# A change to a kernel

A Trainium2 kernel in raw Bass. Each change is traced through the code before it is run; then its result is given, and at the end why.

## The inputs

From the reference program:

~~~python
kernel_name = 'mk_adaln_ffn_d1_seqx_r8_59e4d1'
~~~

The reference program's inputs, by name, type and shape:

~~~text
x: float32 [16, 128, 256]
cond_2048: float32 [16, 256]
L0_cond_ada_w: float32 [256, 1536]
L0_cond_ada_b: float32 [1536]
L0_cond_qkv_w: float32 [256, 6144]
L0_cond_qkv_b: float32 [6144]
L0_cond_out_w: float32 [2048, 256]
L0_cond_out_b: float32 [256]
L0_cond_ffn_w1: float32 [256, 1024]
L0_cond_ffn_b1: float32 [1024]
L0_cond_ffn_w2: float32 [1024, 256]
L0_cond_ffn_b2: float32 [256]
L0_ffn_attn_norm_w: float32 [256]
L0_ffn_q_w: float32 [2048, 256]
L0_ffn_k_w: float32 [512, 256]
L0_ffn_v_w: float32 [512, 256]
L0_ffn_o_w: float32 [256, 2048]
L0_ffn_q_norm_w: float32 [128]
L0_ffn_k_norm_w: float32 [128]
L0_ffn_ffn_norm_w: float32 [256]
L0_ffn_gate_w: float32 [8, 256]
L0_ffn_wg: float32 [8, 176, 256]
L0_ffn_wu: float32 [8, 176, 256]
L0_ffn_wd: float32 [8, 256, 176]
~~~

## The kernel

This version passes the check below. Parts that the changes do not touch are left out, as marked.

~~~python
import concourse.bass as bass
from concourse import mybir
from contextlib import ExitStack
F32 = mybir.dt.float32
F32R = mybir.dt.float32r
BF16 = mybir.dt.bfloat16
I32 = mybir.dt.int32
U32 = mybir.dt.uint32
ALU = mybir.AluOpType
ACT = mybir.ActivationFunctionType
X = mybir.AxisListType.X
B, T, D = 16, 128, 256
P = 128
KD = D // P
GB = 4
NG = B // GB
GT = GB * T
H, DH = 16, 128
# ... lines 19 to 22 left out
E, I = 8, 176
IC = I // 2
CH = 8
BA = 12
K0 = 2 * (BA - GB) - (E - 1)
K1 = 2 * BA - (E - 1) - K0
NT = 2 * B + E - 1
K2 = NT - K0 - K1
T1, T2 = K0, K0 + K1
A_DONE = 2 * BA + E - 1
# ... lines 33 to 35 left out
SCALE = DH ** -0.5
EPS = 1e-6
KB = 1024
def program(nc, ins, out):
    ctx = ExitStack()
    with ctx:
# ... lines 42 to 53 left out
        def sem(name):
            return ctx.enter_context(nc.semaphore(name))
        xres = sb("xres", [P, B, D])
        act_t = sb("act_t", [P, KD, B * T])
        cur_hi = sb("cur_hi", [P, KD, GT], F32R)
        cur_lo = sb("cur_lo", [P, KD, GT], F32R)
# ... lines 60 to 63 left out
        ada_t = sb("ada_t", [P, 4, KD, B])
        ada_bt = sb("ada_bt", [P, 12])
        bqkv = sb("bqkv", [P, 3, H])
        b1 = sb("b1", [P, NF])
        norm_w = sb("norm_w", [P, 2, KD])
        bn = sb("bn", [P, GB, 6])
# ... lines 70 to 80 left out
        WORK = W + 128 * KB
# ... lines 82 to 98 left out
        cond_t = sb("cond_t", [P, KD, B], at=WORK + 30 * KB)
# ... lines 100 to 152 left out
        early = place["act_t"][0]
# ... lines 154 to 157 left out
        h_t = sb("h_t", [P, KD, GT], at=early)
# ... lines 159 to 163 left out
        etile = sb("etile", [P, NT], at=W + 25 * KB + 256)
        goal = sb("goal", [P, 12], U32, at=W + 25 * KB + 512)
        e16 = sb("e16", [P, E], at=W + 25 * KB + 576)
        first = sb("first", [P, 3 * E], at=W + 25 * KB + 608)
# ... lines 168 to 178 left out
        before = sb("before", [P, E, E], at=W + 27 * KB + 256)
# ... lines 180 to 190 left out
        weight = sb("weight", [P, 2, B], at=W + 31 * KB + 768)
        tile_f = sb("tile_f", [P, K2], at=W + 31 * KB + 896)
        tile_e = sb("tile_e", [P, NT], I32, at=W + 27 * KB + 768)
        e_base = sb("e_base", [P, E], at=W + 30 * KB + 896)
        acc = sb("acc", [P, E], at=W + 30 * KB + 928)
        base_i = sb("base_i", [P, NT], I32, at=W + 26 * KB)
# ... lines 197 to 199 left out
        match = sb("match", [P, 2, BA, E], at=place["gt"][0])
# ... lines 201 to 208 left out
        xt_hi = sb("xt_hi", [P, 2, KD * P], F32R, at=place["cur_hi"][0])
        xt_lo = sb("xt_lo", [P, 2, KD * P], F32R, at=place["cur_hi"][0] + 2 * KB)
        ht = sb("ht", [IC, 2, 2 * P], at=place["cur_lo"][0])
# ... lines 212 to 214 left out
        got_t = sb("got_t", [P, B, 2, D], at=W + 80 * KB)
        x0 = sb("x0", [P, B, D], at=W2 + 16 * KB)
        bank = [ctx.enter_context(nc.psum_tensor(f"bank{i}", [P, 512], F32)) for i in range(8)]
        xs_dram = nc.dram_tensor("token_scratch", (ROWS, DW), F32).ap()
        y_dram = nc.dram_tensor("expert_scratch", (B * 2 * T, D), F32).ap()
# ... lines 220 to 225 stand in the diff
        PAIR = 48
        RING0 = (PAIR - 16, PAIR, PAIR, PAIR)
        d_scratch = sem("d_scratch")
        d_gate = sem("d_gate")
        d_wq, d_wkv, d_oproj, d_rope = sem("d_wq"), sem("d_wkv"), sem("d_oproj"), sem("d_rope")
        d_w3 = [sem(f"d_w3{k}") for k in range(KD)]
        d_wd, d_router = sem("d_wd"), sem("d_router")
        d_send = [sem(f"d_send{c}") for c in range(3)]
        SENT = 16 * 2 * GB
# ... lines 235 to 241 stand in the diff
        w_lo1p = sem("w_lo1p")
        def lo1(c, i):
            return (w_lo1p, 3 * c + i + 1) if c < 2 else (w_lo1, 3 * (c - 2) + i + 1)
        w_hi2, w_lo2 = sem("w_hi2"), sem("w_lo2")
        n_bn, n_st, n_ve, n_rs, n_xn, n_tp, n_ev = (
# ... lines 247 to 252 stand in the diff
            sem(f"a_{x}") for x in ("q", "k", "v", "mx", "ex", "ri", "pn", "pt", "oh", "ol"))
        r_gb, r_b, r_mul, r_x = sem("r_gb"), sem("r_b"), sem("r_mul"), sem("r_x")
        f_up, f_dp, f_g, f_h, f_l = (sem(f"f_{x}") for x in ("up", "dp", "g", "h", "l"))
        w_ohi3, w_olo3 = sem("w_ohi3"), sem("w_olo3")
        w_hi3, w_lo3, g_tab = sem("w_hi3"), sem("w_lo3"), sem("g_tab")
        g_kp, g_vp, g_qp, g_tp, g_qtp, g_op, g_pvp, g_ktp, g_sp = (
            sem(f"g_{x}") for x in ("kp", "vp", "qp", "tp", "qtp", "op", "pvp", "ktp", "sp"))
        g_ex, g_ksq, g_sq, g_ph, g_vh, g_qt, g_oh, g_kt = (
            sem(f"g_{x}") for x in ("ex", "ksq", "sq", "ph", "vh", "qt", "oh", "kt"))
        g_x, g_mx, g_nb, g_kb, g_qb, g_ks, g_kr, g_ss, g_ri, g_ol = (
            sem(f"g_{x}") for x in ("x", "mx", "nb", "kb", "qb", "ks", "kr", "ss", "ri", "ol"))
        g_ka, g_rk, g_kv, g_qr, g_rq, g_qv, g_pn = (
            sem(f"g_{x}") for x in ("ka", "rk", "kv", "qr", "rq", "qv", "pn"))
        w_hi4, w_lo4 = sem("w_hi4"), sem("w_lo4")
        e_xp, e_xh, e_xl, e_gu, e_sg, e_h, e_hp, e_hh, e_dp, e_o = (
            sem(f"e_{x}") for x in ("xp", "xh", "xl", "gu", "sg", "h", "hp", "hh", "dp", "o"))
        t_lg, t_ex, t_v0, t_v, t_cb = (
            sem(f"t_{x}") for x in ("lg", "ex", "v0", "v", "cb"))
# ... lines 271 to 276 stand in the diff
        S_PLACE = [s + GS for s in S_PLACE0]
        S_LIST = (S_PLACE[1] + L0, S_PLACE[2] + L1, S_PLACE[3] + L2)
        S_WEIGHT, S_WEIGHT1 = S_LIST[2] + 3, S_LIST[2] + 6
        sent = [(d_send[0], SENT), (d_send[0], 2 * SENT), (d_send[1], SENT), (d_send[2], SENT)]
# ... lines 281 to 304 left out
        def attention2(step, expert=None):
            for u in range(4 * GB):
                step(Step(0, u, True))
            for g in range(1, NG):
                for u in range(4 * GB):
                    step(Step(g, u, False))
            for u in DRAIN:
# ... lines 312 to 317 stand in the diff
        def pair_part(c, i):
            hs, cs = slice(2 * c, 2 * c + 2), slice(2 * DH * c, 2 * DH * (c + 1))
            if i == 0:
                return [w[:, hs].rearrange("p h c k d -> p (h c k d)") for w in (wqk_lo, wqk_raw, wqk_hi)]
# ... lines 322 to 329 left out
        def _(sp):
            def load_x(g):
                sp.dma_start(xres[:, g * GB:(g + 1) * GB, :],
                             ins["x"][g * GB:(g + 1) * GB].rearrange("b t d -> t b d")).then_inc(d_x[g], 16)
            def load_pair(c):
                hs, cs = slice(2 * c, 2 * c + 2), slice(2 * DH * c, 2 * DH * (c + 1))
# ... lines 336 to 346 stand in the diff
            load_x(1)
            for c in range(2, H // 2):
                load_pair(c)
            sp.dma_start(b1[:], ins["b1"]).then_inc(d_small, 16)
            sp.dma_start(norm_w[:], ins["norm_w"]).then_inc(d_small, 16)
            sp.dma_start(obias[:], ins["out_b"].partition_broadcast(P)).then_inc(d_small, 16)
            for g in range(2, NG):
                load_x(g)
# ... lines 355 to 357 left out
            sp.wait_ge(n_tp, 2 * NG)
            sp.dma_start(gate[:], gates_dram[0:GB, 0, :].partition_broadcast(P)).then_inc(d_gate, 16)
            for g in range(1, NG):
                sp.wait_ge(n_tp, 2 * (NG + g))
                sp.dma_start(gate[:], gates_dram[bass.ds(g * GB, GB), 0, :].partition_broadcast(P)).then_inc(d_gate, 16)
            sp.wait_ge(a_kp, 3 * H + 8)
            sp.dma_start(w1_raw[:], ins["w1"]).then_inc(d_w1, 16)
            sp.dma_start(w2_raw[:], ins["w2"]).then_inc(d_w2, 16)
            sp.wait_ge(a_vp, NG * H)
            sp.dma_start(wkv_raw[:], ins["wkv"]).then_inc(d_wkv, 16)
            sp.dma_start(wq_raw[:], ins["wq"]).then_inc(d_wq, 16)
            sp.wait_ge(a_op, NG * H)
            sp.dma_start(wo2_raw[:], ins["wo2"]).then_inc(d_oproj, 16)
            sp.dma_start(rope[:], ins["qk_norm"].partition_broadcast(P)).then_inc(d_rope, 16)
            sp.dma_start(cos_sin[:], ins["cos_sin"]).then_inc(d_rope, 16)
            sp.wait_ge(r_b, BIASED)
            sp.dma_start(obias[:], ins["b2"].partition_broadcast(P)).then_inc(d_small, 16)
            sp.wait_ge(n_tp, 2 * (2 * NG))
            sp.dma_start(gate[:], gates_dram[0:GB, 1, :].partition_broadcast(P)).then_inc(d_gate, 16)
            for g in range(1, NG):
                sp.wait_ge(n_tp, 2 * (2 * NG + g))
                sp.dma_start(gate[:], gates_dram[bass.ds(g * GB, GB), 1, :].partition_broadcast(P)).then_inc(d_gate, 16)
            sp.wait_ge(f_up, NG * NF)
            sp.wait_ge(f_dp, NG * NF)
            sp.dma_start(w3_raw[0][:], ins["w3"][0]).then_inc(d_w3[0], 16)
            sp.dma_start(rw[:], ins["rw"]).then_inc(d_router, 16)
            sp.dma_start(w_row[:], ins["w_row"].partition_broadcast(P)).then_inc(d_router, 16)
# ... lines 385 to 387 left out
            sp.wait_ge(c_lo, KD * 3 * NG)
            sp.dma_start(w3_raw[1][:], ins["w3"][1]).then_inc(d_w3[1], 16)
            def load_tile(i):
                if i == 0:
                    sp.wait_ge(g_vp, B)
                    sp.wait_ge(s_v, S_LIST[0])
                    sp.wait_ge(*sent[1])
                if i == T1:
                    sp.wait_ge(s_v, S_LIST[1])
                    sp.wait_ge(*sent[2])
                if i == T2:
                    sp.wait_ge(s_v, S_LIST[2])
# ... lines 400 to 404 left out
                sp.dma_start(xs[:, i % NX], xs_dram[bass.ds(at, P)]).then_inc(d_ring[i % NX], 16)
            def load_result(b):
                if b == 0:
                    sp.wait_ge(g_op, NG * 4 * GB)
                if b in (0, BA):
                    last = (A_DONE if b == 0 else NT) - 1
                    for s in range(NO):
                        sp.wait_ge(d_eo[s], 16 * ((last - s) // NO + 1))
# ... lines 413 to 419 stand in the diff
                    sp.wait_ge(g_sp, NG * 4 * GB)
                    sp.wait_ge(g_pvp, NG * 4 * GB)
                sp.dma_start(x0[:, g * GB:(g + 1) * GB],
                             ins["x"][g * GB:(g + 1) * GB].rearrange("b t d -> t b d")).then_inc(d_x[g], 16)
# ... lines 424 to 427 left out
            sp.dma_start(wd[:], ins["wd"]).then_inc(d_wd, 16)
            for i in range(NX - 1, NT):
                load_tile(i)
                if i in (12, 15, 18, 21):
# ... lines 432 to 442 stand in the diff
        def _(pool):
            nc.gpsimd.memset(neg_half[:], -0.5).then_inc(consts, 1)
            nc.gpsimd.memset(ident[:], 0.0).then_inc(consts, 1)
# ... lines 446 to 449 left out
            def norm(n, rms=False):
                pool.wait_ge(n_st, n + 1)
                nc.gpsimd.tensor_tensor(vare[:], mv[:, :, 1], eps[:, 0:GB], ALU.add).then_inc(n_ve, 1)
                if rms:
                    nc.gpsimd.tensor_tensor(mean2[:], mv[:, :, 0], mv[:, :, 0], ALU.mult).then_inc(n_m2, 1)
# ... lines 455 to 461 left out
            for c, i in ((c, i) for c in range(2) for i in range(3)):
                lo, raw, hi = pair_part(c, i)
                if c == 0 and i == 1:
                    pool.wait_ge(c_lo, KD)
                pool.wait_ge(w_hi1, 3 * c + i + 1)
                nc.gpsimd.tensor_tensor(lo, raw, hi.bitcast(F32), ALU.subtract).then_inc(w_lo1p, 1)
            def sequence_bias(g, b):
                pool.wait_ge(d_small, 16 * 3)
                pool.wait_ge(d_gate, 16 * (g + 1))
                if b > 0:
                    pool.wait_ge(r_b, GB * g + b)
                nc.gpsimd.tensor_tensor(gb1[:], gate[:, b], obias[:], ALU.mult).then_inc(r_gb, 1)
                xs = xres[:, bass.ds(g * GB + b, 1), :].rearrange("p a d -> p (a d)")
                pool.wait_ge(r_gb, GB * g + b + 1)
                nc.gpsimd.tensor_tensor(xs, xs, gb1[:], ALU.add).then_inc(r_b, 1)
            def gated_bias(g):
                pool.wait_ge(d_small, 16 * 4)
                pool.wait_ge(d_gate, 16 * (NG + g + 1))
                if g > 0:
                    pool.wait_ge(r_b, BIASED + g)
                nc.gpsimd.tensor_tensor(gb2[:], gate[:], obias[:].unsqueeze(1).broadcast_to([P, GB, D]),
                                        ALU.mult).then_inc(r_gb, 1)
            def add_bias(g):
                pool.wait_ge(r_gb, BIASED + g + 1)
                xg = xres[:, g * GB:(g + 1) * GB]
                nc.gpsimd.tensor_tensor(xg, xg, gb2[:], ALU.add).then_inc(r_b, 1)
            def normalise(n, h):
                pool.wait_ge(a_ri, n + 1)
                nc.gpsimd.tensor_tensor(p1[:, h % 2], p1[:, h % 2],
                                        rinv[:, h % 2].unsqueeze(2).broadcast_to([P, GB, T]),
                                        ALU.mult).then_inc(a_pn, 1)
            def attention1(g, first):
                for h in range(H):
# ... lines 495 to 504 left out
                    if g == NG - 1 and h == 12:
                        pool.wait_ge(w_hi2, 1)
                        nc.gpsimd.tensor_tensor(w1_lo[:, 0:NF // 2], w1_raw[:, 0:NF // 2],
                                                w1_hi[:, 0:NF // 2].bitcast(F32), ALU.subtract).then_inc(w_lo2, 1)
# ... lines 509 to 522 left out
            def send(r, j):
                b, k = j // 2, j % 2
                if j == 0:
                    if r == 0:
                        pool.wait_ge(d_scratch, 32)
                    pool.wait_ge(s_v, S_PLACE[r])
# ... lines 529 to 546 left out
            def step(s):
# ... lines 548 to 563 left out
                if s.live(3):
                    pool.wait_ge(g_ri, n - 2)
                    nc.gpsimd.tensor_tensor(p2[:, (s.u - 3) % 2], p2[:, (s.u - 3) % 2],
                                            rinv[:, (s.u - 3) % 2].unsqueeze(2).broadcast_to([P, REP, T]),
                                            ALU.mult).then_inc(g_pn, 1)
# ... lines 569 to 587 left out
                if s.g == NG - 1 and W31_STEP <= s.u < W31_STEP + 4:
                    for t in (2 * (s.u - W31_STEP), 2 * (s.u - W31_STEP) + 1):
                        pool.wait_ge(w_hi4, E + t + 1)
                        nc.gpsimd.tensor_tensor(w3_lo[1][:, t], w3_raw[1][:, t], w3_hi[1][:, t].bitcast(F32),
                                                ALU.subtract).then_inc(w_lo4p, 1)
# ... lines 593 to 611 left out
            def add_input(g):
                pool.wait_ge(d_x[g], 32)
                if g == 0:
                    pool.wait_ge(g_x, B)
                if g == NG - 1:
# ... lines 617 to 622 stand in the diff
            attention2(step, expert)
            for i in range(FIRST, NT + 3):
                if i == 9 - TILES:
                    for j in range(2 * GB):
                        send(NG - 1, j)
# ... lines 628 to 633 stand in the diff
                act.wait_ge(t_v0, 2 * r + 2)
                nc.scalar.activation(probs[:], probs[:], ACT.Exp).then_inc(t_ex, 1)
            def cur_ahead(g, k):
                act.wait_ge(n_ev, 2 * (NG + g + 2))
                nc.scalar.activation(ffn_in[(g + 1) % 2][0][:, k], act_t[:, k, bass.ds((g + 1) % NG * GT, GT)],
                                     ACT.Copy).then_inc(c_hi, 1)
            def cur(c, g):
                for k in range(KD):
                    nc.scalar.activation(cur_hi[:, k], act_t[:, k, bass.ds(g * GT, GT)], ACT.Copy).then_inc(c_hi, 1)
            def split_pair(c):
# ... lines 644 to 646 left out
                else:
                    act.wait_ge(d_ring[c], PAIR)
                if c == 4:
                    act.wait_ge(ada_p, 2)
                    act.wait_ge(ada_s, 9)
# ... lines 652 to 672 stand in the diff
                if not isinstance(n, int) or n >= 2:
                    act.wait_ge(a_tp, n - 1)
                for b in range(GB):
                    last = nc.scalar.activation(p1[:, h % 2, b], bank[3][:, b * T:(b + 1) * T], ACT.Exp,
                                                bias=nmax[:, h % 2, b:b + 1], accum_out=rsum[:, h % 2, b:b + 1])
                last.then_inc(a_ex, 1)
            def o_hi(n, h):
# ... lines 680 to 682 left out
                nc.scalar.activation(o1_hi[:, h % 2], bank[5][:], ACT.Identity,
                                     bias=bqkv[:, 2, h:h + 1]).then_inc(a_oh, 1)
            def attention1(g, first):
                for h in range(H):
                    n = g * H + h
                    if h == 0 and not first:
                        act.wait_ge(n_ev, 2 * (g + 1))
# ... lines 690 to 696 left out
                    nc.scalar.activation(q1[:, h % 2], bank[0][:], ACT.Identity, scale=SCALE,
                                         bias=bqkv[:, 0, h:h + 1]).then_inc(a_q, 1)
# ... lines 699 to 705 left out
                    nc.scalar.activation(v1[:, h // 2 % 2, h % 2 * 2:h % 2 * 2 + 2],
                                         bank[2][:].rearrange("p (b d) -> p b d", b=2), ACT.Copy).then_inc(a_v, 1)
# ... lines 708 to 711 left out
            def split2(weights, half):
# ... lines 713 to 716 left out
                nc.scalar.activation(hi[:, fs], raw[:, fs], ACT.Copy).then_inc(w_hi2, 1)
# ... lines 718 to 722 left out
            def split3(c):
                act.wait_ge(d_wkv, 16)
                nc.scalar.activation(wkv_hi[:, :, bass.ds(c * 256, 256)], wkv_raw[:, :, bass.ds(c * 256, 256)],
                                     ACT.Copy).then_inc(w_hi3, 1)
                act.wait_ge(d_wq, 16)
                nc.scalar.activation(wq_hi[:, :, bass.ds(c * 512, 512)], wq_raw[:, :, bass.ds(c * 512, 512)],
                                     ACT.Copy).then_inc(w_hi3, 1)
            def split_out(c):
                act.wait_ge(d_oproj, 16)
                nc.scalar.activation(wo2_hi[:, bass.ds(c * 4, 4)], wo2_raw[:, bass.ds(c * 4, 4)],
                                     ACT.Copy).then_inc(w_ohi3, 1)
            n = NG * H
            act.wait_ge(n_ev, 2 * (NG + 1))
# ... lines 736 to 741 left out
            def h_round(m, f, first):
# ... lines 743 to 745 left out
                nc.scalar.activation(h_hi[:, f % 2], hf[:, f % 2], ACT.Copy).then_inc(f_h, 1)
# ... lines 747 to 773 left out
            def step(s):
                n, new_seq = s.n, s.new() and s.kv == 0
                if s.u == 0:
                    if not s.first:
                        act.wait_ge(n_ev, 2 * (2 * NG + s.g + 1))
# ... lines 779 to 783 left out
                if s.live(3):
# ... lines 785 to 787 left out
                    for j in range(REP):
                        last = nc.scalar.activation(p2[:, (s.u - 3) % 2, j], bank[3][:, j * T:(j + 1) * T], ACT.Exp,
                                                    scale=rq[:, (s.u - 3) % 4, j:j + 1],
# ... lines 791 to 793 left out
                if new_seq:
# ... lines 795 to 797 left out
                    nc.scalar.activation(ksq[:], bank[1][:], ACT.Square, scale=SCALE).then_inc(g_ksq, 1)
                if s.new():
# ... lines 800 to 802 left out
                    nc.scalar.activation(sq[:], bank[0][:], ACT.Square, scale=SCALE).then_inc(g_sq, 1)
                if s.u == 12 and not s.first:
                    router_exp(s.g - 1)
                if s.live(5):
# ... lines 807 to 809 left out
                    nc.scalar.activation(o2_hi[:], bank[6][:], ACT.Copy).then_inc(g_oh, 1)
                if s.live(1):
# ... lines 812 to 814 left out
                    nc.scalar.activation(q_t[:, (s.u - 1) % 2], bank[4][:], ACT.Copy).then_inc(g_qt, 1)
                if s.live(4):
# ... lines 817 to 819 left out
                    nc.scalar.activation(pt2[:], bank[5][:], ACT.Copy).then_inc(g_ph, 1)
                if new_seq:
# ... lines 822 to 826 left out
                    nc.scalar.activation(v2[:, s.b % 2], bank[2][:], ACT.Copy).then_inc(g_vh, 1)
                if s.new() and s.kv == 1:
# ... lines 829 to 831 left out
                    nc.scalar.activation(k_t[:, s.b % 2], bank[1][:], ACT.Copy).then_inc(g_kt, 1)
                if s.first and s.u == 3:
                    split_out(NG - 1)
                if s.first and W3_STEP <= s.u < W3_STEP + E:
                    act.wait_ge(d_w3[0], 16)
                    nc.scalar.activation(w3_hi[0][:, s.u - W3_STEP], w3_raw[0][:, s.u - W3_STEP], ACT.Copy).then_inc(w_hi4, 1)
                if s.g == NG - 1 and W31_STEP <= s.u < W31_STEP + 4:
                    act.wait_ge(d_w3[1], 16)
                    for t in (2 * (s.u - W31_STEP), 2 * (s.u - W31_STEP) + 1):
                        nc.scalar.activation(w3_hi[1][:, t], w3_raw[1][:, t], ACT.Copy).then_inc(w_hi4, 1)
# ... lines 842 to 845 left out
            def x_hi(i):
# ... lines 847 to 849 left out
                nc.scalar.activation(xt_hi[:, i % 2], bank[0][:, 0:D], ACT.Copy).then_inc(e_xh, 1)
# ... lines 851 to 855 left out
            def h_out(i):
# ... lines 857 to 859 left out
                nc.scalar.activation(ht[:, i % 2], bank[3][0:IC, 0:D], ACT.Copy).then_inc(e_hh, 1)
            def expert_out(i):
                act.wait_ge(e_dp, i + 1)
                if i == 0:
                    act.wait_ge(g_qr, NG * 4 * GB)
                    act.wait_ge(g_ss, NG * 4 * GB)
# ... lines 866 to 871 stand in the diff
            def expert(i):
                if i == 7 - TILES:
                    row_half(4 * NG - 1, 1, bank[7])
                if i < NT:
# ... lines 876 to 878 left out
                if 0 <= i - 1 < NT:
# ... lines 880 to 882 left out
                if 0 <= i - 2 < NT:
                    h_out(i - 2)
                if 0 <= i - 3 < NT:
                    expert_out(i - 3)
# ... lines 887 to 892 stand in the diff
                for b in range(GB):
                    last = nc.vector.bn_stats(bn[:, b], xres[:, bass.ds(g * GB + b, 1), :].rearrange("p a d -> p (a d)"))
                last.then_inc(n_bn, 1)
            def norm_sums():
                for b in range(GB):
                    last = nc.vector.bn_aggr(mv[:, b], bn[:, b])
                last.then_inc(n_st, 1)
            def norm_apply(n, g):
                dve.wait_ge(n_rs, n + 1)
                for b in range(GB):
                    last = nc.vector.tensor_scalar(xn[:, b], xres[:, bass.ds(g * GB + b, 1), :].rearrange("p a d -> p (a d)"),
                                                   mv[:, b, 0:1], rstd[:, b:b + 1], ALU.subtract, ALU.mult)
                last.then_inc(n_xn, 1)
            def norm_apply_rms(n, g):
                dve.wait_ge(n_rs, n + 1)
                for b in range(GB):
                    last = nc.vector.tensor_scalar(xn[:, b], xres[:, bass.ds(g * GB + b, 1), :].rearrange("p a d -> p (a d)"),
                                                   rstd[:, b:b + 1], None, ALU.mult)
                last.then_inc(n_xn, 1)
            def norm_rows(n, g):
                dve.wait_ge(n_rs, n + 1)
                dve.wait_ge(d_router, 32)
                for b in range(GB):
                    last = nc.vector.scalar_tensor_tensor(
                        out=rows[:, b, 0:D], in0=xres[:, bass.ds(g * GB + b, 1), :].rearrange("p a d -> p (a d)"),
                        scalar=rstd[:, b:b + 1], in1=w_row[:], op0=ALU.mult, op1=ALU.mult)
                last.then_inc(n_xn, 1)
            def rows_turned(n, g, k, src):
                dve.wait_ge(n_tp, 2 * n + k + 1)
                nc.vector.tensor_copy(h_t[:, k], src[:]).then_inc(n_ev, 1)
            def norm_weight(n, g, k, kind, src):
                dve.wait_ge(n_tp, 2 * n + k + 1)
                nc.vector.tensor_scalar(span(act_t, k, g), src[:], norm_w[:, kind, k:k + 1], None,
                                        ALU.mult).then_inc(n_ev, 1)
            def norm_ada(n, g, k, kind, src):
                dve.wait_ge(n_tp, 2 * n + k + 1)
                for b in range(GB):
                    last = nc.vector.tensor_scalar(span(act_t, k, g, b, 1), src[:, b * T:(b + 1) * T],
                                                   ada_t[:, 2 * kind + 1, k, bass.ds(g * GB + b, 1)],
                                                   ada_t[:, 2 * kind, k, bass.ds(g * GB + b, 1)], ALU.mult, ALU.add)
                last.then_inc(n_ev, 1)
            def routing_part(r, part, src=None):
                p = probs[:]
                wide = [P, GB, E]
                if part == 0:
# ... lines 938 to 941 left out
                    nc.vector.tensor_tensor(p, lg, r4[:, 0].unsqueeze(2).broadcast_to(wide), ALU.subtract).then_inc(t_v0, 1)
# ... lines 943 to 949 left out
                if part == 1:
# ... lines 951 to 955 left out
                    inc(nc.vector.tensor_tensor(p, p, r4[:, 2].unsqueeze(2).broadcast_to(wide), ALU.mult))
# ... lines 957 to 977 left out
                if part == 4:
# ... lines 979 to 988 left out
                    nc.vector.tensor_tensor(comb[:, bass.ds(r * GB, GB), :], p, r4[:, 1].unsqueeze(2).broadcast_to(wide),
                                            ALU.mult).then_inc(t_cb, 1)
            def place_rows(r, part):
                sl, tw = slot[:, r * GB:(r + 1) * GB], two[:, :, r * GB:(r + 1) * GB]
                done = [S_PLACE0[r] + part]
                def after():
                    dve.wait_ge(s_v, done[0])
                def inc(i):
                    done[0] += 1
                    i.then_inc(s_v, 1)
# ... lines 999 to 1021 left out
            def list_steps(p):
# ... lines 1023 to 1026 left out
                def after():
                    dve.wait_ge(s_v, done[0])
                def inc(i):
                    done[0] += 1
                    i.then_inc(s_v, 1)
# ... lines 1032 to 1083 left out
                def addresses():
                    after()
                    inc(nc.vector.tensor_tensor(
                        ah[:], ps[:], end[:, 0:m - 1].unsqueeze(1).broadcast_to([P, k, m - 1]), ALU.mult))
# ... lines 1088 to 1093 left out
                    inc(nc.vector.tensor_scalar(base_i[:, at:at + k], tile_f[:, 0:k], float(P), None, ALU.mult))
                def consumed():
                    if p < 2:
                        inc(nc.vector.tensor_scalar(full[:], skip[:, 0:E], -1.0, float(k), ALU.mult, ALU.add))
# ... lines 1098 to 1104 left out
            def weights(b0, n, after, inc):
# ... lines 1106 to 1110 left out
                inc(nc.vector.tensor_tensor(
                    mt, mt, comb[:, b0:b0 + n].unsqueeze(1).broadcast_to([P, 2, n, E]), ALU.mult))
                after()
                inc(nc.vector.tensor_reduce(weight[:, :, b0:b0 + n], mt, X, ALU.add))
            def seq_weights(b0, n, s0):
                done = [s0]
                def after():
                    dve.wait_ge(s_v, done[0])
                def inc(i):
                    done[0] += 1
                    i.then_inc(s_v, 1)
                after()
                weights(b0, n, after, inc)
            def cur_rest_ahead(g, k):
                hi, lo = ffn_in[(g + 1) % 2]
                dve.wait_ge(c_hi, KD * (NG + g + 1) + k + 1)
                nc.vector.tensor_tensor(lo[:, k], act_t[:, k, bass.ds((g + 1) % NG * GT, GT)], hi[:, k].bitcast(F32),
                                        ALU.subtract).then_inc(c_lo, 1)
            def cur_rest(c, g):
                for k in range(KD):
                    dve.wait_ge(c_hi, KD * c + k + 1)
                    nc.vector.tensor_tensor(cur_lo[:, k], act_t[:, k, bass.ds(g * GT, GT)], cur_hi[:, k].bitcast(F32),
                                            ALU.subtract).then_inc(c_lo, 1)
            def residual_scale(r, j):
# ... lines 1135 to 1138 left out
                nc.vector.tensor_tensor(gate[:, 2 * j:2 * j + 2], bank[6 + j][:].rearrange("p (b d) -> p b d", b=2),
                                        gate[:, 2 * j:2 * j + 2], ALU.mult).then_inc(r_mul, 1)
            def residual_add(r, g):
                if r >= NG:
                    dve.wait_ge(r_b, BIASED + r - NG + 1)
                for j in range(2):
                    xs = xres[:, bass.ds(g * GB + 2 * j, 2), :]
                    dve.wait_ge(r_mul, 2 * r + j + 1)
                    nc.vector.tensor_tensor(xs, xs, gate[:, 2 * j:2 * j + 2], ALU.add).then_inc(r_x, 1)
            def ada_vectors(chunks):
                for i, c in chunks:
                    for k in range(KD):
                        nc.vector.tensor_scalar(ada_t[:, i, k], bank[7][:, (i * KD + k) * B:(i * KD + k + 1) * B],
                                                ada_bt[:, c * KD + k:c * KD + k + 1], float(i % 2),
                                                ALU.add, ALU.add).then_inc(ada_s, 1)
            def split_part(c, i):
                lo, raw, hi = pair_part(c, i)
# ... lines 1156 to 1170 stand in the diff
                                        negate=True).then_inc(a_mx, 1)
            def p_t(n):
                dve.wait_ge(a_tp, n + 1)
                if not isinstance(n, int) or n >= 1:
# ... lines 1175 to 1179 left out
            def o_lo(n, h):
                dve.wait_ge(a_oh, n + 1)
                nc.vector.scalar_tensor_tensor(out=o1_lo[:, h % 2], in0=bank[5][:], scalar=bqkv[:, 2, h:h + 1],
                                               in1=o1_hi[:, h % 2].bitcast(F32), op0=ALU.add,
                                               op1=ALU.subtract).then_inc(a_ol, 1)
            def attention1(g, first):
                for h in range(H):
# ... lines 1187 to 1193 stand in the diff
                    if job and job.part == 0:
                        if first:
                            dve.wait_ge(d_x[job.g], 16)
                        else:
# ... lines 1198 to 1210 left out
                    if job and job.part == 0:
                        norm_stats(job.g)
                        dve.wait_ge(n_bn, job.n + 1)
# ... lines 1214 to 1219 left out
                    nc.vector.tensor_scalar(k1[:, h % 2], bank[1][:], bqkv[:, 1, h:h + 1], None, ALU.add).then_inc(a_k, 1)
# ... lines 1221 to 1235 left out
            def split2(weights, half):
# ... lines 1237 to 1240 left out
                nc.vector.tensor_tensor(lo[:, fs], raw[:, fs], hi[:, fs].bitcast(F32), ALU.subtract).then_inc(w_lo2, 1)
# ... lines 1242 to 1244 left out
            def split3(c):
                for i, (lo, hi, raw, w) in enumerate(((wkv_lo, wkv_hi, wkv_raw, 256), (wq_lo, wq_hi, wq_raw, 512))):
                    cols = bass.ds(c * w, w)
                    dve.wait_ge(w_hi3, 2 * c + i + 1)
                    nc.vector.tensor_tensor(lo[:, :, cols], raw[:, :, cols], hi[:, :, cols].bitcast(F32),
                                            ALU.subtract).then_inc(w_lo3, 1)
            def split_out(c):
                tiles = bass.ds(c * 4, 4)
                dve.wait_ge(w_ohi3, c + 1)
                nc.vector.tensor_tensor(wo2_lo[:, tiles], wo2_raw[:, tiles], wo2_hi[:, tiles].bitcast(F32),
                                        ALU.subtract).then_inc(w_olo3, 1)
# ... lines 1256 to 1262 left out
            def h_rest(m, f, first):
# ... lines 1264 to 1268 left out
                nc.vector.tensor_tensor(h_lo[:, f % 2], hf[:, f % 2], h_hi[:, f % 2].bitcast(F32),
                                        ALU.subtract).then_inc(f_l, 1)
            def ffn1(g, first):
                done = NG - 1 if first else g - 1
                for f in range(NF):
                    m = g * NF + f
                    if f == 4:
                        dve.wait_ge(n_bn, 2 * NG + g)
# ... lines 1277 to 1304 left out
                    if f == 6:
                        split3(g)
                        if first:
                            dve.wait_ge(d_rope, 32)
                            for i in range(4):
                                nc.vector.scalar_tensor_tensor(out=rope[:, i], in0=rope[:, i], scalar=SCALE if i < 2 else 1.0,
                                                               in1=cos_sin[:, i % 2], op0=ALU.mult,
                                                               op1=ALU.mult).then_inc(g_tab, 1)
# ... lines 1313 to 1326 left out
            def rotate(out_cos, out_sin, src, table, cos_free, sin_free, done):
# ... lines 1328 to 1334 left out
                nc.vector.tensor_tensor(out_sin.rearrange("p (h c d) -> p h c d", c=2, d=DH // 2),
                                        src.rearrange("p (h c d) -> p h c d", c=2, d=DH // 2)[:, :, ::-1, :],
                                        rope[:, table + 1].rearrange("p (c d) -> p c d", c=2).unsqueeze(1)
                                        .broadcast_to([P, 4, 2, DH // 2]), ALU.mult).then_inc(done, 1)
            list0, list1, list2 = list_steps(0), list_steps(1), list_steps(2)
            def step(s):
# ... lines 1341 to 1350 left out
                if s.first and s.u == 14:
# ... lines 1352 to 1355 left out
                    nc.vector.tensor_scalar(e_base[:], iota[:, 0:E], float(CAP), None, ALU.mult).then_inc(g_tab, 1)
# ... lines 1357 to 1367 left out
                if s.live(3):
# ... lines 1369 to 1373 left out
                    nc.vector.tensor_tensor(nb[:, (s.u - 3) % 2], nmax[:, (s.u - 3) % 2], rq[:, (s.u - 3) % 4],
                                            ALU.mult).then_inc(g_nb, 1)
# ... lines 1376 to 1382 left out
                if s.u == 7:
                    dve.wait_ge(n_bn, prev + 1)
                if s.first and s.u == 1:
                    rotate_queries()
                if s.new() and s.kv == 1:
# ... lines 1388 to 1390 left out
                    nc.vector.tensor_tensor(kh, kh, rk[:].unsqueeze(2).broadcast_to([P, HKV, DH]),
                                            ALU.mult).then_inc(g_kr, 1)
# ... lines 1393 to 1415 left out
                if s.live(5):
                    dve.wait_ge(g_oh, n - 4)
                    nc.vector.tensor_tensor(o2_lo[:], bank[6][:], o2_hi[:].bitcast(F32), ALU.subtract).then_inc(g_ol, 1)
# ... lines 1419 to 1449 left out
                if s.first and W3_STEP <= s.u < W3_STEP + E:
                    t = s.u - W3_STEP
                    dve.wait_ge(w_hi4, t + 1)
                    nc.vector.tensor_tensor(w3_lo[0][:, t], w3_raw[0][:, t], w3_hi[0][:, t].bitcast(F32),
                                            ALU.subtract).then_inc(w_lo4, 1)
                if s.u == 4 * GB + 5:
                    dve.wait_ge(g_x, B)
                    nc.vector.bn_stats(bn[:, GB - 1], xres[:, B - 1]).then_inc(n_bn, 1)
                    dve.wait_ge(n_bn, 4 * NG)
# ... lines 1459 to 1469 left out
                if s.u == 4 * GB + 4:
                    dve.wait_ge(g_x, B - 1)
                    for b in range(GB - 1):
                        nc.vector.bn_stats(bn[:, b], xres[:, BA + b])
            def x_lo(i):
# ... lines 1475 to 1477 left out
                nc.vector.tensor_tensor(xt_lo[:, i % 2], bank[0][:, 0:D],
                                        xt_hi[:, i % 2].bitcast(F32), ALU.subtract).then_inc(e_xl, 1)
            def goals(i):
                c = i % NX
                if i in (0, T1, T2):
                    dve.wait_ge(s_v, S_LIST[(0, T1, T2).index(i)])
                nc.vector.scalar_tensor_tensor(out=goal[:, i % 12:i % 12 + 1], in0=xs[:, c, D:D + 1], scalar=etile[:, i:i + 1],
                                               in1=xs[:, c, D + 1:DW], op0=ALU.not_equal, op1=ALU.add).then_inc(s_goal, 1)
            def hidden(i):
# ... lines 1487 to 1489 left out
                nc.vector.tensor_tensor(h3[:, i % 2], sg[:, i % 2], bank[1 + i % 2][:, I:2 * I],
                                        ALU.mult).then_inc(e_h, 1)
            def result(b):
                xb = xres[:, b]
                dve.wait_ge(r_in, b // GB + 1)
                dve.wait_ge(s_v, S_WEIGHT if b < BA else S_WEIGHT1)
# ... lines 1496 to 1502 stand in the diff
            def expert(i):
                if i == 7 - TILES:
                    rows_turned(last_norm, NG - 1, 0, bank[6])
# ... lines 1506 to 1511 left out
                if i < NT:
# ... lines 1513 to 1521 left out
                if 0 <= i - 1 < NT:
# ... lines 1523 to 1529 left out
                    list2[3]()
                    list2[4]()
                if i == 13 - TILES:
# ... lines 1533 to 1545 stand in the diff
            def norm_transposes(n, k, dst):
                src = xn if n < 3 * NG else rows
                for b in range(GB):
                    last = pe.transpose(dst[:, b * T:(b + 1) * T], src[:, b, k * P:(k + 1) * P], ident[:])
                last.then_inc(n_tp, 1)
            def ada_columns(chunks):
                for i, c in chunks:
                    for k in range(KD):
                        for j in range(KD):
                            last = pe.matmul(bank[7][:, (i * KD + k) * B:(i * KD + k + 1) * B],
                                             ada_w[:, j, c * D + k * P:c * D + (k + 1) * P], cond_t[:, j],
                                             start=(j == 0), stop=(j == KD - 1))
                return last
            def idle_turns(count):
                for i in range(count):
# ... lines 1561 to 1573 stand in the diff
            def project(dst, h, c, new=None):
                for k in range(KD):
                    input_tile(new, k)
                    for i, (l, r) in enumerate(split_products(wqk_hi[:, h, c, k], wqk_lo[:, h, c, k],
                                                              cur_hi[:, k], cur_lo[:, k])):
# ... lines 1579 to 1618 left out
            def attention1(g, first):
                for h in range(H):
# ... lines 1621 to 1632 left out
                    def pair_values(j):
                        bs = slice((h % 2 * 2 + j) * T, (h % 2 * 2 + j + 1) * T)
                        for k in range(KD):
                            for i, (l, r) in enumerate(split_products(cur_hi[:, k, bs], cur_lo[:, k, bs],
# ... lines 1637 to 1641 left out
                    if late:
# ... lines 1643 to 1646 left out
                        pe.wait_ge(n_ev, 2 * past.n + past.part - 1)
# ... lines 1648 to 1712 left out
            def ffn1(g, first):
                for f in range(3 if first else 0, NF):
# ... lines 1715 to 1729 left out
                    if f == 6:
# ... lines 1731 to 1734 left out
                        pe.wait_ge(n_ev, 2 * (2 * NG + g - 1))
# ... lines 1736 to 1748 left out
            def router_product(r, dst):
                pe.wait_ge(d_router, 32)
                pe.wait_ge(n_ev, 2 * (3 * NG + r + 1))
# ... lines 1752 to 1766 left out
            def step(s):
                n, new_seq = s.n, s.new() and s.kv == 0
                def keys_queries():
                    if new_seq:
                        if s.had(4):
                            pe.wait_ge(g_kt, s.seq)
                        if s.u == 12:
                            pe.wait_ge(n_ev, 2 * (3 * NG + s.g))
# ... lines 1775 to 1798 left out
                def values():
# ... lines 1800 to 1805 left out
                    if s.u == 0 and s.g >= 2:
                        pe.wait_ge(s_v, S_PLACE0[s.g - 2] + 1)
# ... lines 1808 to 2015 left out
~~~

## The check

Each version is built for the chip and then run in the instruction-level simulator with its race detector on. The run must end, and the outputs must be finite and agree with the reference within bounds. A version can fail by a data race, a semaphore race, a deadlock, NaN or inf, wrong values, a read of memory that it has not written, or a refusal by the build. The simulator fills memory that was never written with NaN and refuses most reads of bytes that still belong to an earlier tile.

## Change 1, to the kernel above

~~~diff
--- before.py
+++ after.py
@@ -220,6 +220,7 @@
         gates_dram = nc.dram_tensor("gates_scratch", (B, 2, D), F32).ap()
         d_x = [sem(f"d_x{g}") for g in range(NG)]
         d_first, d_small = sem("d_first"), sem("d_small")
+        d_half, d_cond, d_bqkv = sem("d_half"), sem("d_cond"), sem("d_bqkv")
         d_ada1, d_ada2, d_bg = sem("d_ada1"), sem("d_ada2"), sem("d_bg")
         d_ring = [sem(f"d_ring{c}") for c in range(H // 2)]
         d_pair0 = sem("d_pair0")
@@ -235,7 +236,7 @@
         d_eo = [sem(f"d_eo{s}") for s in range(6)]
         d_w1, d_w2 = sem("d_w1"), sem("d_w2")
         got_at = [(d_w1, 16), (d_w2, 16), (d_wq, 16), (d_wkv, 16), (d_oproj, 16), (d_ada1, 16), (d_ada2, 16), (d_rope, 32),
-                  (d_first, 48), (d_gate, 16 * 2 * NG), (d_router, 32), (d_wd, 16)] + [(d, PAIR) for d in d_ring[4:8]]
+                  (d_first, 16), (d_gate, 16 * 2 * NG), (d_router, 32), (d_wd, 16)] + [(d, PAIR) for d in d_ring[4:8]]
         d_out = sem("d_out")
         consts, ada_p, ada_s, bq_s = sem("consts"), sem("ada_p"), sem("ada_s"), sem("bq_s")
         w_hi1, w_lo1 = sem("w_hi1"), sem("w_lo1")
@@ -247,6 +248,7 @@
             sem(f"n_{x}") for x in ("bn", "st", "ve", "rs", "xn", "tp", "ev"))
         n_m2 = sem("n_m2")
         c_hi, c_lo = sem("c_hi"), sem("c_lo")
+        c_first = [sem(f"c_first{k}") for k in range(KD)]
         a_qp, a_kp, a_vp, a_sp, a_tp, a_pvp, a_op = (
             sem(f"a_{x}") for x in ("qp", "kp", "vp", "sp", "tp", "pvp", "op"))
         a_q, a_k, a_v, a_mx, a_ex, a_ri, a_pn, a_pt, a_oh, a_ol = (
@@ -271,6 +273,8 @@
         s_rank, s_v = sem("s_rank"), sem("s_v")
         w_lo4p, s_goal = sem("w_lo4p"), sem("s_goal")
         r_in, m_y = sem("r_in"), sem("m_y")
+        m_w, m_p = sem("m_w"), sem("m_p")
+        POOLED = 2
         RV = 11
         GS, L0, L1, L2 = 7, 18, 21, 18
         S_PLACE0 = (0, GS, 2 * GS + L0, 3 * GS + L0 + L1)
@@ -312,6 +316,7 @@
                 step(Step(NG - 1, u, False))
                 if expert and u >= DRAIN[TILES]:
                     expert(u - DRAIN[TILES])
+        FETCHED = A_DONE + 6
         W3_STEP = 5
         W31_STEP = 13
         BIASED = GB * NG
@@ -336,11 +341,11 @@
                 sp.dma_start(wqk_raw[:, hs], ins["wqk"][:, hs]).then_inc(d_ring[c] if c else d_pair0, 16)
                 sp.dma_start(wv_raw[:, :, cs], ins["wv"][:, :, cs]).then_inc(d_ring[c], 16)
                 sp.dma_start(wo_raw[:, hs], ins["wo"][:, hs]).then_inc(d_ring[c], 16)
-            load_x(0)
-            sp.dma_start(cond_t[:], ins["cond_t"]).then_inc(d_first, 16)
+            sp.dma_start(xres[:, 0:2, :], ins["x"][0:2].rearrange("b t d -> t b d")).then_inc(d_x[0], 16)
+            sp.dma_start(cond_t[:], ins["cond_t"]).then_inc(d_cond, 16)
             sp.dma_start(ada_bt[:], ins["ada_bt"]).then_inc(d_first, 16)
-            sp.dma_start(bqkv[:], ins["bqkv"]).then_inc(d_first, 16)
             load_pair(0)
+            sp.dma_start(bqkv[:], ins["bqkv"]).then_inc(d_bqkv, 16)
             load_pair(1)
             sp.dma_start(ada_w[:, :, 2 * D:], ins["ada_w"][:, :, 2 * D:]).then_inc(d_ada2, 16)
             sp.dma_start(ada_bg[:], ins["ada_bg"]).then_inc(d_bg, 16)
@@ -413,7 +418,10 @@
                 sp.dma_start(got_t[:, b], y_dram[2 * T * b:2 * T * (b + 1)].rearrange("(t k) d -> t k d", k=2)
                              ).then_inc(got_at[b][0], 16)
             def store_result(b):
-                sp.wait_ge(m_y, 2 * b + 2)
+                if b < POOLED:
+                    sp.wait_ge(m_p, 2 * b + 2)
+                else:
+                    sp.wait_ge(m_y, 2 * (b - POOLED) + 2)
                 sp.dma_start(out[b], xres[:, b]).then_inc(d_out, 16)
             def load_input(g):
                 if g == 0:
@@ -432,11 +440,16 @@
                     load_input((i - 12) // 3)
             for b in range(BA):
                 load_result(b)
-            for b in range(BA - 3):
+            for b in range(POOLED, 6):
                 store_result(b)
+            store_result(0)
+            for b in range(6, 9):
+                store_result(b)
+            store_result(1)
+            store_result(9)
             for b in range(BA, B):
                 load_result(b)
-            for b in range(BA - 3, B):
+            for b in range(10, B):
                 store_result(b)
             sp.wait_ge(d_out, 16 * B)
         @block.gpsimd
@@ -617,6 +630,13 @@
                     pool.wait_ge(n_xn, 4 * NG)
                 xg = xres[:, g * GB:(g + 1) * GB]
                 nc.gpsimd.tensor_tensor(xg, xg, x0[:, g * GB:(g + 1) * GB], ALU.add).then_inc(r_in, 1)
+            def pooled_add(b, k):
+                xb = xres[:, b]
+                pool.wait_ge(m_w, 2 * b + k + 1)
+                pool.wait_ge(r_in, 1)
+                if k == 1:
+                    pool.wait_ge(m_p, 2 * b + 1)
+                nc.gpsimd.tensor_tensor(xb, xb, got_t[:, b, k], ALU.add).then_inc(m_p, 1)
             def expert(i):
                 if i >= 3:
                     deliver(i - 3)
@@ -628,6 +648,8 @@
                 expert(i)
                 if i in (20, 23, 26, 29):
                     add_input((i - 20) // 3)
+                if FETCHED + 1 <= i < FETCHED + 1 + 2 * POOLED:
+                    pooled_add((i - FETCHED - 1) // 2, (i - FETCHED - 1) % 2)
         @block.scalar
         def _(act):
             def router_exp(r):
@@ -652,21 +674,21 @@
                     act.wait_ge(d_scratch, 16)
                 nc.scalar.activation(wqk_hi[:, hs], wqk_raw[:, hs], ACT.Copy).then_inc(w_hi1, 1)
                 if c == 0:
+                    act.wait_ge(d_bqkv, 16)
+                    nc.scalar.activation(bqkv[:, 0], bqkv[:, 0], ACT.Copy, scale=SCALE).then_inc(bq_s, 1)
                     act.wait_ge(ada_s, 4)
                     act.wait_ge(n_tp, KD)
                     for b in range(GB):
                         last = nc.scalar.activation(act_t[:, 1, b * T:(b + 1) * T], bank[1][:, b * T:(b + 1) * T], ACT.Identity,
                                                     scale=ada_t[:, 1, 1, b:b + 1], bias=ada_t[:, 0, 1, b:b + 1])
-                    last.then_inc(n_ev, 1)
-                    act.wait_ge(n_ev, KD)
-                    for k in range(KD):
-                        nc.scalar.activation(cur_hi[:, k], act_t[:, k, 0:GT], ACT.Copy).then_inc(c_hi, 1)
+                    last.then_inc(c_first[1], 1)
+                    act.wait_ge(c_first[1], 1)
+                    nc.scalar.activation(cur_hi[:, 1], act_t[:, 1, 0:GT], ACT.Copy).then_inc(c_hi, KD)
                     act.wait_ge(d_ring[0], PAIR - 16)
                 nc.scalar.activation(wv_hi[:, :, cs], wv_raw[:, :, cs], ACT.Copy).then_inc(w_hi1, 1)
                 nc.scalar.activation(wo_hi[:, hs], wo_raw[:, hs], ACT.Copy).then_inc(w_hi1, 1)
+            nc.scalar.dma_start(xres[:, 2:4, :], ins["x"][2:4].rearrange("b t d -> t b d")).then_inc(d_half, 16)
             nc.scalar.dma_start(ada_w[:, :, 0:2 * D], ins["ada_w"][:, :, 0:2 * D]).then_inc(d_ada1, 16)
-            act.wait_ge(d_first, 48)
-            nc.scalar.activation(bqkv[:, 0], bqkv[:, 0], ACT.Copy, scale=SCALE).then_inc(bq_s, 1)
             split_pair(0)
             def exps(n, h):
                 act.wait_ge(a_mx, n + 1)
@@ -866,6 +888,12 @@
                 if i >= NO:
                     act.wait_ge(d_eo[i % NO], 16 * (i // NO))
                 nc.scalar.activation(eo[:, i % NO], bank[4 + i % 2][:, 0:D], ACT.Copy).then_inc(e_o, 1)
+            def weigh(b):
+                act.wait_ge(s_v, S_WEIGHT)
+                act.wait_ge(got_at[b][0], got_at[b][1] + 16)
+                for k in range(2):
+                    nc.scalar.activation(got_t[:, b, k], got_t[:, b, k], ACT.Copy,
+                                         scale=weight[:, k, b:b + 1]).then_inc(m_w, 1)
             def row_half(n, k, src):
                 act.wait_ge(n_tp, 2 * n + k + 1)
                 nc.scalar.activation(h_t[:, k], src[:], ACT.Copy).then_inc(n_ev, 1)
@@ -887,6 +915,8 @@
             attention2(step)
             for i in range(FIRST, NT + 3):
                 expert(i)
+                if FETCHED <= i < FETCHED + POOLED:
+                    weigh(i - FETCHED)
         @block.vector
         def _(dve):
             def norm_stats(g):
@@ -1156,15 +1186,33 @@
                 dve.wait_ge(w_hi1, 3 * c + i + 1)
                 nc.vector.tensor_tensor(lo, raw, hi.bitcast(F32), ALU.subtract).then_inc(w_lo1, 1)
             dve.wait_ge(d_x[0], 16)
-            norm_stats(0)
+            for b in range(2):
+                nc.vector.bn_stats(bn[:, b], xres[:, b])
+            dve.wait_ge(d_half, 16)
+            for b in range(2, GB):
+                last = nc.vector.bn_stats(bn[:, b], xres[:, b])
+            last.then_inc(n_bn, 1)
             dve.wait_ge(n_bn, 1)
             norm_sums()
             norm_apply(0, 0)
             dve.wait_ge(ada_p, 1)
-            dve.wait_ge(d_first, 48)
+            dve.wait_ge(d_first, 16)
             ada_vectors(((0, 0), (1, 1)))
             dve.wait_ge(ada_s, 4)
-            norm_ada(0, 0, 0, 0, bank[0])
+            dve.wait_ge(n_tp, 1)
+            for b in range(GB):
+                last = nc.vector.tensor_scalar(act_t[:, 0, b * T:(b + 1) * T], bank[0][:, b * T:(b + 1) * T],
+                                               ada_t[:, 1, 0, b:b + 1], ada_t[:, 0, 0, b:b + 1], ALU.mult, ALU.add)
+            last.then_inc(c_first[0], 1)
+            dve.wait_ge(c_first[0], 1)
+            nc.vector.tensor_copy(cur_hi[:, 0], act_t[:, 0, 0:GT]).then_inc(n_ev, KD)
+            dve.wait_ge(n_ev, KD)
+            for k in range(KD):
+                if k == 1:
+                    dve.wait_ge(c_hi, KD)
+                nc.vector.tensor_tensor(cur_lo[:, k], act_t[:, k, 0:GT], cur_hi[:, k].bitcast(F32),
+                                        ALU.subtract).then_inc(c_lo, 1)
+            dve.wait_ge(d_bqkv, 16)
             def row_max(n, h):
                 dve.wait_ge(a_sp, n + 1)
                 nc.vector.tensor_reduce(nmax[:, h % 2], bank[3][:].rearrange("p (b s) -> p b s", b=GB), X, ALU.max,
@@ -1187,7 +1235,7 @@
                     n = g * H + h
                     job = background_norm(g, h, first)
                     past = background_norm(g, h - 1, first)
-                    if h == 0:
+                    if h == 0 and not first:
                         cur_rest(g, g)
                     if past and past.part >= 2:
                         norm_ada(past.n, past.g, past.part - 2, past.kind, bank[4])
@@ -1496,7 +1544,7 @@
                 dve.wait_ge(got_at[b][0], got_at[b][1] + 16)
                 nc.vector.scalar_tensor_tensor(out=xb, in0=got_t[:, b, 0], scalar=weight[:, 0, b:b + 1], in1=xb,
                                                op0=ALU.mult, op1=ALU.add).then_inc(m_y, 1)
-                dve.wait_ge(m_y, 2 * b + 1)
+                dve.wait_ge(m_y, 2 * (b - POOLED) + 1)
                 nc.vector.scalar_tensor_tensor(out=xb, in0=got_t[:, b, 1], scalar=weight[:, 1, b:b + 1], in1=xb,
                                                op0=ALU.mult, op1=ALU.add).then_inc(m_y, 1)
             last_norm = 4 * NG - 1
@@ -1533,13 +1581,12 @@
                     seq_weights(0, BA, S_LIST[2])
                     seq_weights(BA, GB, S_LIST[2] + 3)
             attention2(step)
-            FETCHED = A_DONE + 6
             for i in range(FIRST, NT + 3):
                 expert(i)
                 if i >= FETCHED:
-                    result(2 * (i - FETCHED))
-                    result(2 * (i - FETCHED) + 1)
-            for b in range(2 * (NT + 3 - FETCHED), B):
+                    result(POOLED + 2 * (i - FETCHED))
+                    result(POOLED + 2 * (i - FETCHED) + 1)
+            for b in range(POOLED + 2 * (NT + 3 - FETCHED), B):
                 result(b)
         @block.tensor
         def _(pe):
@@ -1561,13 +1608,13 @@
                     pe.transpose(bank[6][:, 0:P], ident[:], ident[:])
             pe.wait_ge(consts, 4)
             idle_turns(28)
-            pe.wait_ge(d_first, 48)
+            pe.wait_ge(d_cond, 16)
             pe.wait_ge(d_ada1, 16)
             ada_columns(((0, 0), (1, 1))).then_inc(ada_p, 1)
             pe.wait_ge(n_xn, 1)
             for k in range(KD):
                 norm_transposes(0, k, bank[k])
-            idle_turns(23)
+            idle_turns(21)
             def input_tile(c, k):
                 if c is not None:
                     pe.wait_ge(c_lo, KD * c + k + 1)
~~~

### Trace

1. The hunks in order.
- Semaphores: `d_half, d_cond, d_bqkv` are added. `got_at[8]` has base 16 on `d_first`. `c_first[0..1]`, `m_w`, `m_p` and `POOLED = 2` are new, and `FETCHED` moves to the outer scope.
- SP, head: `xres[:, 0:2]` goes on `d_x[0]`, `cond_t` on `d_cond`, and `bqkv` on `d_bqkv` after `load_pair(0)`.
- SP, tail: `store_result` takes `m_p` for b < 2 and shifted `m_y` otherwise, in a new store order.
- Pool: `pooled_add(b, k)` adds `got_t` into `xres`.
- ACT: the `bqkv` scale moves into `split_pair(0)`. The half for k = 1 raises `c_first[1]` and adds KD to `c_hi`. A DMA of `xres[:, 2:4]` is issued, and `weigh` is added.
- DVE: split `bn_stats`; inline norm for k = 0; `cur_hi[:, 0]` and `cur_lo` for group 0; no `cur_rest` when first; `result` counts shifted by `POOLED`.
- PE: waits on `d_cond`, and 21 idle turns instead of 23.

2. Does each reader of group 0 of `xres` wait for its half? DVE waits `d_x[0]` 16 for b = 0, 1, then `d_half` 16 for b = 2, 3. The last `bn_stats` raises `n_bn`, and `norm_apply` follows on DVE. Later writers such as `sequence_bias` sit behind `d_gate`, which SP issues after `n_tp`, which follows `n_xn`. `add_input(0)` waits `d_x[0]` 32: 16 from the head plus 16 from `load_input(0)`, so the count holds.

3. `d_first` now receives only `ada_bt`, 16. DVE waits 16 before `ada_vectors`. PE waits `d_cond` before reading `cond_t`. `load_result(8)` lifts `d_first` to 32, and `result(8)` waits 16 + 16. Consistent.

4. `bqkv`: ACT waits `d_bqkv` 16 before scaling row 0, so its later reads of row 2 are behind that wait. DVE waits `d_bqkv` 16 before attention, which covers `k1` (row 1) and `o_lo` (row 2). `bq_s` still rises by 1, and its value is unchanged.

5. Can the head deadlock? ACT issues the `xres` and `ada_w` DMAs before `split_pair(0)`, so `d_half` and `d_ada1` depend on no compute. PE makes `ada_p` from `d_cond` and `d_ada1`. DVE makes `n_xn`, then `ada_s` 4. PE makes `n_tp` 2. ACT, after `d_bqkv`, `ada_s` 4 and `n_tp` 2, makes `c_first[1]`, then `c_hi` 2. DVE needs `n_ev` 2 (its own copy) and `c_hi` 2. SP issues `bqkv` after the four DMAs of `load_pair(0)`, which wait on nothing printed. No cycle.

6. Data in the inline norm. DVE's `tensor_scalar` reads bank 0 after `n_tp` 1, with `ada_t[:, 1, 0]` as scale and `ada_t[:, 0, 0]` as shift; these are the operands of `norm_ada` with kind 0, k 0. `c_first[0]` separates `act_t[:, 0]` from the copy. `n_ev` 2 separates `cur_hi[:, 0]` from the subtraction. For k = 1 the wait `c_hi` 2 covers both ACT's `cur_hi[:, 1]` and, through `c_first[1]`, its `act_t[:, 1]`. Every same-engine read after a write has a wait, as the Trainium skill's VectorE page requires.

7. Counts. `n_ev` gets 2 in one increment and `c_hi` 2 in one; `c_lo` gets 2 single ones. For g = 1, `cur_rest(1, 1)` waits `c_hi` 2 + k + 1, so the base agrees. Is a compute increment of 2 legal? The Trainium skill overview says compute semaphores step by 1, without saying that a builder refuses another amount. This stays a small open risk.

8. Does the weaker meaning of `n_ev` 2 and `c_lo` 1 expose bank 1? Formerly `c_lo` 1 implied that ACT had read bank 1. Now `c_lo` 1 implies only that DVE has read bank 0. PE's `project` calls `input_tile(new, k)` before each k, so `c_lo` 2 precedes its k = 1 products. If the first `project` targets bank 0 (the query bank, since ACT reads `bank[0]` for `q1`), every later write of bank 1 is behind `c_lo` 2, hence behind ACT's read. If the key bank came first, a PE write could meet ACT's read in bank 1. The call order is in lines left out (1621 to 1632). Nothing printed shows keys first.

9. Later overwrites of `cur_hi`: for g > 0 ACT waits `n_ev` 2(g + 1), which follows DVE's write of `cur_hi[:, 0]`. Pool's `c_lo` KD wait before its second part is still met by DVE's group 0 subtractions.

10. Tail numbers: `A_DONE` = 31, `FETCHED` = 37, NT = 39, last i = 41. ACT runs `weigh(0)` at 37 and `weigh(1)` at 38. Pool runs `pooled_add` at 38 to 41 as (0,0), (0,1), (1,0), (1,1). DVE runs results 2,3 / 4,5 / 6,7 / 8,9 / 10,11 at 37 to 41, then b from 2 + 10 = 12 to 15. All 16 sequences are covered once.

11. `weigh`: `s_v` S_WEIGHT means the three increments of `weights(0, BA)` are complete. Columns 12 to 15, written later, are other bytes. `got_at[0]` = (`d_w1`, 16), so the wait is 32, after the load of `got_t[:, 0]`. The in-place ACTIVATE takes a [P, 1] fp32 scale, which the ScalarE page allows. Pool waits `m_w` 1 to 4, then `m_p` 2b + 1 between its two adds into the same `xres` row, plus `r_in` 1 for its own `add_input(0)`. All operands are SBUF, so Pool may touch them. DVE no longer handles b = 0, 1.

12. Does ACT's new block at i = 37 close a cycle? It needs SP at `load_result(0)`, hence load tiles through 38 issued and `d_eo` for tiles to 30. Tile 30's output comes from ACT's `expert_out(30)` at i = 33, already past, and `deliver(30)` is at Pool's i = 33. ACT's `expert(37)` itself follows the transpose of tile 37. The slot waits of `load_tile` are left out, but DVE already stopped for the same loads at i = 37. SP issues results 0 to 11 before any store, so `weigh(1)` is not behind a store.

13. SP's stores before the second loads: 2 to 5 need `m_y` 2 to 8; 0 needs `m_p` 2 (Pool i = 39); 6 to 8 need up to 14; 1 needs `m_p` 4 (Pool i = 41); 9 needs 16 (DVE i = 40). None needs loads 12 to 15. Pool's i = 41 needs `e_o` from ACT i = 41, which does not wait on SP's stores. Then loads 12 to 15 run, and stores 10 to 15 need `m_y` up to 28; DVE makes 14 × 2 = 28. `d_out` reaches 16 × 16.

14. `result`'s inner wait is 2(b − 2) + 1: for b = 2 it is 1, for b = 15 it is 27, matching DVE's own count. The idle turns write bank 6 only and carry no wait.

15. Weighing: no printed line shows a fault. The riskiest access is PE's first write into bank 1 after ACT's group 0 read; it is closed by `c_lo` 2 through `dve.wait_ge(c_hi, KD)`, provided the query projection goes first. The compute increments of KD are the second doubt. The forecast is a pass.

Verdict before the run: it passes the check (chance of passing: 80 in 100).

### Result

The version passed the check.

## Why change 1 passed

A near version failed with a semaphore race:

~~~text
SemaphoreRace: DVE (I-5534) waits for semaphore $104 d_first >= 16, which can be met by SP (I-213) (incremented it to 16) and also by SP (I-217) (incremented it to 32): on hardware the wait may pass after either.
~~~

From that version to this one:

~~~diff
--- before.py
+++ after.py
@@ -221,5 +221,5 @@
         d_x = [sem(f"d_x{g}") for g in range(NG)]
         d_first, d_small = sem("d_first"), sem("d_small")
-        d_half, d_cond = sem("d_half"), sem("d_cond")
+        d_half, d_cond, d_bqkv = sem("d_half"), sem("d_cond"), sem("d_bqkv")
         d_ada1, d_ada2, d_bg = sem("d_ada1"), sem("d_ada2"), sem("d_bg")
         d_ring = [sem(f"d_ring{c}") for c in range(H // 2)]
@@ -237,5 +237,5 @@
         d_w1, d_w2 = sem("d_w1"), sem("d_w2")
         got_at = [(d_w1, 16), (d_w2, 16), (d_wq, 16), (d_wkv, 16), (d_oproj, 16), (d_ada1, 16), (d_ada2, 16), (d_rope, 32),
-                  (d_first, 32), (d_gate, 16 * 2 * NG), (d_router, 32), (d_wd, 16)] + [(d, PAIR) for d in d_ring[4:8]]
+                  (d_first, 16), (d_gate, 16 * 2 * NG), (d_router, 32), (d_wd, 16)] + [(d, PAIR) for d in d_ring[4:8]]
         d_out = sem("d_out")
         consts, ada_p, ada_s, bq_s = sem("consts"), sem("ada_p"), sem("ada_s"), sem("bq_s")
@@ -346,5 +346,5 @@
             sp.dma_start(ada_bt[:], ins["ada_bt"]).then_inc(d_first, 16)
             load_pair(0)
-            sp.dma_start(bqkv[:], ins["bqkv"]).then_inc(d_first, 16)
+            sp.dma_start(bqkv[:], ins["bqkv"]).then_inc(d_bqkv, 16)
             load_pair(1)
             sp.dma_start(ada_w[:, :, 2 * D:], ins["ada_w"][:, :, 2 * D:]).then_inc(d_ada2, 16)
@@ -675,5 +675,5 @@
                 nc.scalar.activation(wqk_hi[:, hs], wqk_raw[:, hs], ACT.Copy).then_inc(w_hi1, 1)
                 if c == 0:
-                    act.wait_ge(d_first, 32)
+                    act.wait_ge(d_bqkv, 16)
                     nc.scalar.activation(bqkv[:, 0], bqkv[:, 0], ACT.Copy, scale=SCALE).then_inc(bq_s, 1)
                     act.wait_ge(ada_s, 4)
@@ -1213,4 +1213,5 @@
                 nc.vector.tensor_tensor(cur_lo[:, k], act_t[:, k, 0:GT], cur_hi[:, k].bitcast(F32),
                                         ALU.subtract).then_inc(c_lo, 1)
+            dve.wait_ge(d_bqkv, 16)
             def row_max(n, h):
                 dve.wait_ge(a_sp, n + 1)
~~~

The fragile place is the head's DMA semaphore `d_first`. In the near version both `ada_bt` and `bqkv` were loaded with `.then_inc(d_first, 16)`, and nothing printed makes one wait for the other. DVE's wait for 16, which guards the read of `ada_bt` in `ada_vectors`, could then be met by either load. The message says exactly this: the wait `d_first >= 16` "can be met by SP (I-213)" and also by "SP (I-217)". Those ids are likely the `ada_bt` and `bqkv` loads.

The rule comes from the message, and the Trainium skill's DMA page supports it: two DMAs in flight on one semaphore can fill a count together, so 16 does not say which has landed.

In the passing version `bqkv` goes `.then_inc(d_bqkv, 16)`, leaving one head increment on `d_first`. ACT waits `act.wait_ge(d_bqkv, 16)` before scaling row 0, and `dve.wait_ge(d_bqkv, 16)` covers DVE's reads of rows 1 and 2. `got_at` moves to `(d_first, 16)`, so `result(8)` waits 32, which is 16 from `ada_bt` plus 16 from `load_result(8)`.

The kernel before the change put three loads on `d_first` but waited for the full 48, which only all three can reach.

On a chip. No chip run of this version is shown, and a pass in the simulator leaves that open.

The trace in hindsight. The forecast was right. Step 3 decided it: `d_first` receives only `ada_bt` in the head, and step 4 covers every `bqkv` reader with `d_bqkv`. One detail is false: step 5 speaks of the four DMAs of `load_pair(0)`, but the printed `load_pair` issues three (`wqk_raw`, `wv_raw`, `wo_raw`); its conclusion does not depend on the count. Step 3 closed on the count and did not ask which DMA could meet it, which is the near version's fault. The result settles for the simulator the doubt in step 7 (an increment of KD on `c_hi` and `n_ev`) and the bank 1 order in step 8. Step 8 assumed the query projection goes first, with the call order in left-out lines; step 12 also named left-out waits.

To carry over. When a DMA wait is lowered so that it covers fewer loads, check that no other load increments the same semaphore unless its issue is made to follow that wait or the landing of the loads still counted, and that every engine that reads a load moved elsewhere is behind a wait on it: its own, or another engine's that its own waits follow.
